# A change to a kernel

A Trainium2 kernel in raw Bass. Each change is traced through the code before it is run; then its result is given, and at the end why.

## The inputs

From the reference program:

~~~python
kernel_name = 'mk_metaformer_d2_conv_nhwc128_5f3189'
~~~

The reference program's inputs, by name, type and shape:

~~~text
x: float32 [64, 56, 56, 128]
L0_conv_qkv_weight: float32 [384, 128]
L0_conv_qkv_bias: float32 [384]
L0_conv_proj_weight: float32 [128, 128]
L0_conv_proj_bias: float32 [128]
L0_conv_rel_bias_table: float32 [169, 4]
L0_ffn_W: float32 [128, 128]
L0_ffn_V: float32 [128, 128]
L0_ffn_gamma: float32 [128]
L0_ffn_beta: float32 [128]
L1_conv_Wf: float32 [128, 128]
L1_conv_bf: float32 [128]
L1_conv_Wi: float32 [128, 128]
L1_conv_bi: float32 [128]
L1_conv_Wd: float32 [128, 128]
L1_conv_bd: float32 [128]
L1_conv_A_real: float32 [64, 7, 7]
L1_conv_A_imag: float32 [64, 7, 7]
L1_conv_B_real: float32 [64, 7, 7]
L1_conv_B_imag: float32 [64, 7, 7]
L1_ffn_gate_w: float32 [64, 128]
L1_ffn_gate_b: float32 [64]
L1_ffn_weight1: float32 [64, 129, 512]
L1_ffn_weight2: float32 [64, 513, 128]
~~~

## The kernel

This version passes the check below. Parts that the changes do not touch are left out, as marked.

~~~python
from contextlib import ExitStack
import numpy as np
import concourse.bass as bass
from concourse import mybir
ALU = mybir.AluOpType
ACT = mybir.ActivationFunctionType
AX = mybir.AxisListType
F32 = mybir.dt.float32
BF16 = mybir.dt.bfloat16
P = 128
C = 128
H = W = 56
S = H * W
T = 2 * W
NT = S // T
GT = 4
NG = NT // GT
WIN = 7
L = WIN * WIN
SHIFT = 3
NW = W // WIN
NH = 4
HD = C // NH
E = 64
HID = 512
OS = 8
TOPK = 8
class Image:
    def __init__(self, idx, half, par):
        self.idx, self.half, self.par = idx, half, par
    def step(self, n):
        idx, par = self.idx + n, (self.par + n) % 2
        half = self.half + (n - par + self.par) // 2
        return Image(idx, half, par)
def wait(eng, sem, value):
    if isinstance(value, int) and value <= 0:
        return
    eng.wait_ge(sem, value)
# ... lines 39 to 51 stand in the diff
                    x1_d, xh_d, gram):
    sems = []
    with ExitStack() as ctx:
        def sb(name, shape, dt=F32):
            return ctx.enter_context(nc.sbuf_tensor(name, shape, dt))
        def ps(name, shape):
            return ctx.enter_context(nc.psum_tensor(name, shape, F32))
        def sem(name):
            s = nc.alloc_semaphore(name)
            sems.append(s)
            return s
        XL = [sb(f"XL{i}", [T, NT, C]) for i in range(2)]
        XR = [sb(f"XR{i}", [T, NT, C]) for i in range(2)]
        XH = [sb(f"XH{i}", [T, NT, C + 1]) for i in range(2)]
        XT = [sb(f"XT{i}", [C, NW, NW, L]) for i in range(2)]
        OTs = [sb(f"OTs{i}", [C, H, W]) for i in range(2)]
        QT = [sb(f"QT{i}", [C, NW * L + 16]) for i in range(2)]
        KB = [sb(f"KB{i}", [C, NW, NH, L]) for i in range(2)]
        Vb = [sb(f"Vb{i}", [P, NW, 2, 66]) for i in range(2)]
        SS = [sb(f"SS{i}", [P, 16, L]) for i in range(2)]
        PP = [sb(f"PP{i}", [P, 4, NH, 64]) for i in range(2)]
        PT = [sb(f"PT{i}", [P, 4, 2, P]) for i in range(2)]
        On = [sb(f"On{i}", [P, 4, C]) for i in range(2)]
        BT = [sb(f"BT{i}", [P, 4, NH, L]) for i in range(2)]
        mx = [sb(f"mx{i}", [P, 16]) for i in range(2)]
        rc = sb("rc", [P, 2, 4, 2])
        wq = sb("wq", [C, 3 * C])
        wp = sb("wp", [C, C])
        ident = sb("ident", [P, P])
        shift = sb("shift", [T, 2, W])
        ones = sb("ones", [P, P])
        qkb = sb("qkb", [C, 3])
        qsb = sb("qsb", [C, 1])
        bvb = sb("bvb", [C, P])
        pbr = sb("pbr", [1, C])
        pbias = sb("pbias", [P, C])
        mk = sb("mk", [P, 4, L])
        rel = sb("rel", [P, NH, L])
        nhalf = sb("nhalf", [T, GT])
        epst = sb("epst", [T, 2, GT])
        st = sb("st", [T, GT, 6])
        mean = [sb(f"mean{i}", [T, GT]) for i in range(2)]
        var = [sb(f"var{i}", [T, GT]) for i in range(2)]
        tmp = sb("tmp", [T, 2, GT])
        rst = [sb(f"rst{i}", [T, GT]) for i in range(2)]
        st2 = sb("st2", [T, GT, 6])
# ... lines 98 to 103 stand in the diff
        pT = ps("pT", [P, 2, 512])
        pX = ps("pX", [P, 512])
        pG = pO[:, 0, 264:264 + C + 1]
        cst = sem("cst"); cst2 = sem("cst2"); ini = sem("ini"); relA = sem("relA")
        relB = sem("relB"); tab = sem("tab"); ctab = sem("ctab"); bvd = sem("bvd"); pbd = sem("pbd")
        pbd2 = sem("pbd2"); zer = sem("zer"); zer2 = sem("zer2"); qsd = sem("qsd"); sh_d = sem("sh_d")
        xl_ld = [sem(f"xl_ld{i}") for i in range(2)]
        xr_ld = [sem(f"xr_ld{i}") for i in range(2)]
        x1_st = [sem(f"x1_st{i}") for i in range(2)]
        xh_st = [sem(f"xh_st{i}") for i in range(2)]
        st_d = sem("st_d"); mo_d = sem("mo_d"); mo2_d = sem("mo2_d"); ag_d = sem("ag_d"); ep_d = sem("ep_d"); rs_d = sem("rs_d"); xn_d = sem("xn_d")
        xt_ps = sem("xt_ps"); xt_sb = sem("xt_sb")
        q_ps = sem("q_ps"); k_ps = sem("k_ps"); q_sb = sem("q_sb"); k_sb = sem("k_sb")
        s_ps = sem("s_ps"); s_add = sem("s_add"); s_mx = sem("s_mx"); s_sub = sem("s_sub"); p_sb = sem("p_sb")
        pt_ps = sem("pt_ps"); pt_sb = sem("pt_sb")
        v_ps = sem("v_ps"); v_sb = sem("v_sb")
# ... lines 120 to 126 stand in the diff
        PROJ = {0: [0, 1], 1: [2], 2: [3], 3: [4], 4: [5], 5: [6]}
        MOM = {s + 1: g for s, g in PROJ.items()}
        GRAM = {s + 2: g for s, g in PROJ.items()}
        UNITS = len(PROJ)
        def bodies(body, eng):
            body(Image(-1, -1, 1), False, False, True)
            body(Image(0, 0, 0), False, True, True)
            body(Image(1, 0, 1), True, True, True)
            if B > 4:
                body(Image(2, 1, 0), True, True, True)
                body(Image(3, 1, 1), True, True, True)
            if B > 6:
                with eng.Fori(0, (B - 6) // 2) as i:
                    body(Image(i * 2 + 4, i + 2, 0), True, True, True)
                    body(Image(i * 2 + 5, i + 2, 1), True, True, True)
            body(Image(B - 2, B // 2 - 1, 0), True, True, True)
            body(Image(B - 1, B // 2 - 1, 1), True, True, False)
            body(Image(B, B // 2, 0), True, False, False)
        block = ctx.enter_context(nc.Block())
        @block.sync
        def _(sp):
            sp.dma_start(wq[:], w_qkvT).then_inc(cst, 16)
            sp.dma_start(wp[:], w_projT).then_inc(cst, 16)
            sp.dma_start(ident[:], ident_d).then_inc(cst, 16)
            sp.dma_start(ones[:], ones_d).then_inc(cst, 16)
            sp.dma_start(qkb[:], qkv_bias.rearrange("(t c) -> c t", t=3), allow_slow_non_contiguous=True).then_inc(cst, 16)
            sp.dma_start(pbr[:], proj_bias.rearrange("(a c) -> a c", a=1)).then_inc(cst, 16)
            sp.dma_start(mk[:], mask).then_inc(cst, 16)
            for b in range(2):
                sp.dma_start(XL[b][:], tokens_of(x, b)).then_inc(xl_ld[b], 16)
            def body(m, prev, main, nxt):
                if main and (nxt or not isinstance(m.idx, int)) and not (isinstance(m.idx, int) and m.idx + 2 >= B):
                    wait(sp, xt_ps, m.idx * NG + NG)
                    sp.dma_start(XL[m.par][:], tokens_of(x, m.idx + 2)).then_inc(xl_ld[m.par], 16)
                if main:
                    wait(sp, x1_st[m.par], m.half * (16 * PIECES))
                    sp.dma_start(XR[m.par][:], tokens_of(x, m.idx)).then_inc(xr_ld[m.par], 16)
                if prev:
                    q = m.step(-1)
                    wait(sp, x1_sb, m.idx * NG)
                    sp.dma_start(tokens_of(x1_d, q.idx), XR[q.par][:]).then_inc(x1_st[q.par], 16)
                    wait(sp, xh_sb, m.idx * NG)
                    sp.dma_start(tokens_of(xh_d, q.idx), XH[q.par][:, :, 0:C]).then_inc(xh_st[q.par], 16)
            bodies(body, sp)
            for i in range(2):
                sp.wait_ge(x1_st[i], B // 2 * 16 * PIECES)
                sp.wait_ge(xh_st[i], B // 2 * 16 * PIECES)
        @block.gpsimd
        def _(pool):
            pool.memset(epst[:, 0, :], 1e-6)
            pool.memset(epst[:, 1, :], 1e-5)
            pool.memset(nhalf[:], -0.5).then_inc(zer2, 1)
            pool.wait_ge(zer2, 1)
            pool.wait_ge(zer, 1)
            for qy in range(WIN):
                for qx in range(WIN):
                    o = (WIN - 1 - qy) * (2 * WIN - 1) + WIN - 1 - qx
                    q = qy * WIN + qx
                    src = bass.AP(tensor=rel_table.tensor, offset=rel_table.offset + o,
                                  ap=[[1, 1], [(2 * WIN - 1) ** 2, NH], [2 * WIN - 1, WIN], [1, WIN]])
                    pool.dma_start(rel[q:q + 1, :, :].rearrange("p h (a b) -> p h a b", a=WIN), src).then_inc(relA, 16)
            pool.wait_ge(relA, 16 * L)
            pool.dma_start(rel[64:64 + L, :, :], rel[0:L, :, :]).then_inc(relB, 16)
            def powers(m, ep_sem, a_sem, r_sem, a, r, base):
                wait(pool, a_sem, base)
                pool.tensor_tensor(r, a, epst[:, m, :], ALU.add).then_inc(ep_sem, 1)
                wait(pool, ep_sem, base)
                pool.tensor_tensor(r, r, nhalf[:, 0:GT], ALU.pow).then_inc(r_sem, 1)
            def body(m, prev, main, nxt):
                n = m.step(1)
                g0 = m.idx * NW
                for wi in range(NW):
                    if nxt and wi < NG:
                        wait(pool, xn_d, n.idx * NG + max(wi - 1, 0))
                        powers(0, ep_d, ag_d, rs_d, var[wi % 2][:], rst[wi % 2][:], n.idx * NG + wi + 1)
                    if main:
                        pool.wait_ge(s_mx, g0 + wi + 1)
                        sv = SS[wi % 2]
                        pool.tensor_tensor(sv[:], sv[:], mx[wi % 2][:].unsqueeze(2).broadcast_to([P, 16, L]),
                                           ALU.subtract).then_inc(s_sub, 1)
                        if wi < NG:
                            if wi == 0:
                                pool.wait_ge(xr_ld[m.par], m.half * (16 * PIECES) + 16 * PIECES)
                                if isinstance(m.idx, int) and m.idx == 0:
                                    pool.wait_ge(pbd2, 1)
                            xr = XR[m.par][:, GT * wi:GT * wi + GT, :]
                            pool.tensor_tensor(xr, xr, pbias[0:T, :].unsqueeze(1).broadcast_to([T, GT, C]),
                                               ALU.add).then_inc(xr_b, 1)
                    if prev and wi in PROJ:
                        for k in PROJ[wi]:
# ... lines 217 to 224 stand in the diff
            for i in range(2):
                dve.memset(QT[i][:], 0.0)
                dve.memset(KB[i][:], 0.0)
                dve.memset(PP[i][:], 0.0)
                dve.memset(Vb[i][:], 0.0).then_inc(ini, 1)
            dve.memset(gram[:], 0.0)
            for i in range(2):
                w = dve.memset(XH[i][:, :, C:C + 1], 1.0)
            w.then_inc(g_z, 1)
            dve.memset(rel[:], 0.0).then_inc(zer, 1)
            dve.wait_ge(ini, 2)
            for i in range(2):
                dve.memset(Vb[i][0:64, :, :, 64:65], 1.0)
                dve.memset(Vb[i][64:P, :, :, 65:66], 1.0).then_inc(ini, 1)
            dve.wait_ge(cst, 16 * 7)
            dve.tensor_scalar(qsb[:], qkb[:, 0:1], float(HD) ** -0.5, None, ALU.mult).then_inc(qsd, 1)
            rows = ident[0:T, 0:T].rearrange("p (r w) -> p r w", r=2)
            dve.tensor_copy(shift[:, :, 0:W - SHIFT], rows[:, :, SHIFT:W])
            dve.tensor_copy(shift[:, :, W - SHIFT:W], rows[:, :, 0:SHIFT]).then_inc(sh_d, 1)
            dve.tensor_copy(bvb[:], qkb[:, 2:3].broadcast_to([C, P])).then_inc(bvd, 1)
            dve.wait_ge(pbd, 1)
            dve.tensor_copy(pbias[:], pV[:, 0:C]).then_inc(pbd2, 1)
            dve.wait_ge(relB, 16)
            for last in range(2):
# ... lines 249 to 261 stand in the diff
                for wi in range(NW):
                    g = g0 + wi
                    if nxt and wi < NG:
                        if wi == 0:
                            dve.wait_ge(xl_ld[n.par], n.half * (16 * PIECES) + 16 * PIECES)
                        wait(dve, rs_d, n.idx * NG + max(wi - 1, 0))
                        wait(dve, xn_d, n.idx * NG + max(wi - 1, 0))
                        stats(XL[n.par][:, GT * wi:GT * wi + GT, :], st, mean[wi % 2][:], var[wi % 2][:],
                              tmp[:, 0, :], st_d, mo_d, ag_d, n.idx * NG + wi + 1)
                    if nxt and wi >= 1:
                        k = wi - 1
                        dve.wait_ge(rs_d, n.idx * NG + k + 1)
                        for t in range(GT):
                            xv = XL[n.par][:, GT * k + t, :]
                            i = dve.tensor_scalar(xv, xv, mean[k % 2][:, t:t + 1], rst[k % 2][:, t:t + 1],
                                                  ALU.subtract, ALU.mult)
                        i.then_inc(xn_d, 1)
                    if main:
                        dve.wait_ge(s_ps, g + 1)
                        wait(dve, p_sb, g - 1)
                        if isinstance(m.idx, int) and g == 0:
                            dve.wait_ge(tab, 8)
                        dve.tensor_tensor(SS[wi % 2][:].rearrange("p (a b) l -> p a (b l)", a=2), pS[:, :, 0:8 * L],
                                          BT[wi == NW - 1][:].rearrange("p (a b) h l -> p a (b h l)", a=2),
                                          ALU.add).then_inc(s_add, 1)
                        dve.wait_ge(s_add, g + 1)
                        dve.tensor_reduce(mx[wi % 2][:], SS[wi % 2][:], AX.X, ALU.max).then_inc(s_mx, 1)
                    if prev and wi in GRAM:
                        u = q.idx * UNITS + list(GRAM).index(wi)
                        dve.wait_ge(g_ps, u + 1)
                        wait(dve, g_sb, u)
                        dve.tensor_tensor(gram[:], gram[:], pG, ALU.add).then_inc(g_sb, 1)
                    if main:
                        dve.wait_ge(v_ps, g + 1)
                        wait(dve, o_ps, g - 1)
                        for o in range(2):
                            i = dve.tensor_copy(Vb[wi % 2][64 * o:64 * o + L, :, :, HD * o:HD * o + HD],
                                                pV[64 * o:64 * o + L, :].rearrange("p (w a d) -> p w a d", w=NW, a=2))
                        i.then_inc(v_sb, 1)
                    if main and not (isinstance(m.idx, int) and g == 0) or (prev and wi == 0):
                        dve.wait_ge(o_ps, g)
                        wait(dve, on_sb, g - 1)
                        dve.reciprocal(rc[:], pO[:, :, 0:264].rearrange("p a (w e) -> p a w e", e=66)[:, :, :, 64:66]
                                       ).then_inc(r_sb, 1)
                        dve.wait_ge(r_sb, g)
                        wait(dve, ot_ps, g - 2)
                        for hp in range(2):
                            i = dve.tensor_tensor(
                                On[(wi + 1) % 2][:, :, 64 * hp:64 * hp + 64].rearrange("p w (h d) -> p w h d", h=2),
                                pO[:, hp, 0:264].rearrange("p (w e) -> p w e", e=66)[:, :, 0:64]
                                .rearrange("p w (h d) -> p w h d", h=2),
                                rc[:, hp, :, :].unsqueeze(3).broadcast_to([P, 4, 2, HD]), ALU.mult)
                        i.then_inc(on_sb, 1)
                    if prev and wi in PROJ:
                        for k in PROJ[wi]:
                            b = q.idx * NG + k
                            dve.wait_ge(pj_ps, b + 1)
                            dve.wait_ge(xr_b, q.idx * NG + NG)
                            n0 = GT * ORDER[k]
                            xv = XR[q.par][:, n0:n0 + GT, :]
                            dve.tensor_tensor(xv, pT[0:T, 1, :].rearrange("p (t c) -> p t c", t=GT), xv,
                                              ALU.add).then_inc(x1_sb, 1)
# ... lines 324 to 343 stand in the diff
        @block.scalar
        def _(act):
            act.wait_ge(qsd, 1)
            act.wait_ge(ini, 4)
            def turn(n, k):
                act.wait_ge(xt_ps, n.idx * NG + k + 1)
                wait(act, v_ps, (n.idx - 1) * NW)
                r0, r1 = 2 * GT * k, 2 * GT * (k + 1)
                cuts = [r0] + [r for r in range(r0 + 1, r1) if (r - SHIFT) % WIN == 0] + [r1]
                for h0, h1 in zip(cuts, cuts[1:]):
                    row, i0 = divmod((h0 - SHIFT) % H, WIN)
                    src = pX[:, W * (h0 - r0):W * (h1 - r0)].rearrange("c (r w k) -> c w r k", w=NW, k=WIN)
                    dst = XT[n.par][:, row, :, :].rearrange("c w (r k) -> c w r k", r=WIN)
                    i = act.copy(dst[:, :, i0:i0 + h1 - h0, :], src)
                i.then_inc(xt_sb, 1)
            def evacuate_qk(g, par):
                act.wait_ge(q_ps, g + 1)
                wait(act, s_ps, g - 1)
                act.activation(QT[par][:, 0:NW * L], pX[:, 0:NW * L], ACT.Identity, bias=qsb[:, 0:1],
                               scale=float(HD) ** -0.5).then_inc(q_sb, 1)
                act.wait_ge(k_ps, g + 1)
                for h in range(NH):
                    r = slice(HD * h, HD * h + HD)
                    i = act.activation(KB[par][r, :, h, :], pV[r, 0:NW * L].rearrange("c (w l) -> c w l", l=L),
                                       ACT.Identity, bias=qkb[r, 1:2])
                i.then_inc(k_sb, 1)
            def body(m, prev, main, nxt):
                n, q = m.step(1), m.step(-1)
                g0 = m.idx * NW
                for wi in range(NW):
                    g = g0 + wi
                    if main and wi + 1 < NW:
                        evacuate_qk(g + 1, (wi + 1) % 2)
                    elif wi == NW - 1 and nxt and main:
                        evacuate_qk(g + 1, 0)
                    if main and not (isinstance(m.idx, int) and g == 0) or (prev and wi == 0):
                        wait(act, o_ps, g - 2)
                        for a in range(2):
                            act.wait_ge(pt_ps, g * 2 - 1 + a)
                            act.copy(PT[(wi + 1) % 2][:, 2 * a:2 * a + 2, :, :].rearrange("p a b c -> p (a b c)"),
                                     pT[:, a, :]).then_inc(pt_sb, 1)
                    if nxt and wi >= 1:
                        turn(n, wi - 1)
                    if (main and not (isinstance(m.idx, int) and g < 2)) or (prev and wi < 2):
                        act.wait_ge(ot_ps, g - 1)
                        im, row = (q, NW - 2 + wi) if wi < 2 else (m, wi - 2)
                        wait(act, pj_ps, (im.idx - 1) * NG)
                        turned = pT[:, 0, :].rearrange("c (w e) -> c w e", w=NW)[:, :, 0:L].rearrange("c w (r k) -> c w r k", r=WIN)
                        r0 = WIN * row + SHIFT
                        for h0, a, e in ((r0, 0, min(WIN, H - r0)), (0, H - r0, WIN)):
                            if a < e:
                                dst = OTs[im.par][:, h0:h0 + e - a, :]
                                act.copy(dst[:, :, SHIFT:SHIFT + W - WIN].rearrange("c r (w k) -> c w r k", w=NW - 1),
                                         turned[:, 0:NW - 1, a:e, :])
# ... lines 398 to 403 stand in the diff
                        act.activation(PP[wi % 2][:].rearrange("p w h k -> p (w h) k")[:, :, 0:L], SS[wi % 2][:],
                                       ACT.Exp).then_inc(p_sb, 1)
                if nxt and not main:
                    evacuate_qk(0, 0)
            bodies(body, act)
        @block.tensor
        def _(pe):
            pe.wait_ge(cst, 16 * 7)
            pe.wait_ge(bvd, 1)
            pe.wait_ge(sh_d, 1)
            pe.wait_ge(g_z, 1)
            pe.matmul(pV[:, 0:C], bvb[:], wp[:], start=True, stop=False)
            pe.matmul(pV[:, 0:C], ones[0:1, :], pbr[:], start=False, stop=True).then_inc(pbd, 1)
            pe.wait_ge(pbd2, 1)
            def windows(im, wi):
                return XT[im.par][:, wi, :, :].rearrange("c w l -> c (w l)")
            def qk(im, wi, g, g_main=True):
                if wi != 2:
                    turned = im.idx * NG + (NG - 1 if wi == 0 and g_main else NG + max(wi - 2, 0))
                    pe.wait_ge(xt_sb, min(turned, B * NG) if isinstance(turned, int) else turned)
                wait(pe, q_sb, g)
                out = pX[:, 0:NW * L]
                pe.matmul(out, wq[:, 0:C], windows(im, wi), start=True, stop=True).then_inc(q_ps, 1)
                wait(pe, v_sb, g - 1)
                wait(pe, k_sb, g)
                out = pV[:, 0:NW * L]
                pe.matmul(out, wq[:, C:2 * C], windows(im, wi), start=True, stop=True).then_inc(k_ps, 1)
            def scores(g, par):
                pe.wait_ge(q_sb, g + 1)
                pe.wait_ge(k_sb, g + 1)
                wait(pe, s_add, g)
                for w in range(NW):
                    p, s = w // 2, w % 2
                    i = pe.matmul(pS[64 * s:64 * s + 64, p // 2, (p % 2) * NH * L:(p % 2 + 1) * NH * L],
                                  QT[par][:, w * L:w * L + 64], KB[par][:, w, :, :].rearrange("c h k -> c (h k)"),
                                  start=True, stop=True)
                i.then_inc(s_ps, 1)
            def turn_probs(g, par):
                pe.wait_ge(p_sb, g + 1)
                wait(pe, ot_sb, g - 1)
                for a in range(2):
# ... lines 445 to 458 left out
                                      wq[:, 2 * C:3 * C].rearrange("c (a b d) -> c a b d", a=2, b=2)[:, :, o, :],
                                      start=True, stop=True)
                i.then_inc(v_ps, 1)
            def turn_x(n, k, g):
                pe.wait_ge(xn_d, n.idx * NG + k + 1)
                wait(pe, xt_sb, n.idx * NG + k)
                wait(pe, q_sb, g)
                for t in range(GT):
                    i = pe.transpose(pX[:, T * t:T * t + T], XL[n.par][:, GT * k + t, :], shift[:].rearrange("p r w -> p (r w)"))
                i.then_inc(xt_ps, 1)
            def weigh(g, par):
                pe.wait_ge(pt_sb, g * 2 + 2)
                pe.wait_ge(v_sb, g + 1)
                wait(pe, on_sb, g)
                for hp in range(2):
                    for w in range(NW):
                        p, s = w // 2, w % 2
                        i = pe.matmul(pO[64 * s:64 * s + 64, hp, 66 * p:66 * p + 66],
                                      PT[par][:, p, hp, 64 * s:64 * s + 64], Vb[par][:, w, hp, :],
                                      start=True, stop=True)
                i.then_inc(o_ps, 1)
            def turn_out(g, par, last_pt):
                pe.wait_ge(on_sb, g + 1)
                wait(pe, pt_sb, last_pt)
                wait(pe, ot_sb, g)
                for p in range(4):
                    i = pe.transpose(pT[:, 0, P * p:P * p + P], On[par][:, p, :], ident[:])
                i.then_inc(ot_ps, 1)
            def body(m, prev, main, nxt):
                n, q = m.step(1), m.step(-1)
                g0 = m.idx * NW
                for wi in range(NW):
                    g = g0 + wi
                    k_issued = main and (wi + 1 < NW or nxt)
                    if main and wi + 1 < NW:
                        qk(m, wi + 1, g + 1)
                    elif main and nxt:
                        qk(n, 0, g + 1)
                    if main:
                        scores(g, wi % 2)
                    if prev and wi in GRAM:
                        pe.wait_ge(xh_sb, q.idx * NG + GRAM[wi][-1] + 1)
                        wait(pe, on_sb, g - 1 if main else g0)
                        tiles = [GT * ORDER[k] + t for k in GRAM[wi] for t in range(GT)]
                        for t in tiles:
                            i = pe.matmul(pG, XH[q.par][:, t, 0:C], XH[q.par][:, t, :], start=t == tiles[0],
                                          stop=t == tiles[-1], skip_group_check=True)
                        i.then_inc(g_ps, 1)
                    first = isinstance(m.idx, int) and m.idx == 0
                    older = (main and not (first and wi == 0)) or (prev and wi == 0)
                    if older:
                        done = (m.idx - 1) * NG + (PROJ[min(wi - 1, 5)][-1] + 1 if wi else 0)
                        wait(pe, x1_sb, done)
                        turn_probs(g - 1, (wi + 1) % 2)
                    if main:
                        values(m, wi, g, k_issued)
                    if nxt and wi >= 1:
                        turn_x(n, wi - 1, g + 2 if main else 0)
                    if older:
                        wait(pe, g_sb, (m.idx - 1) * UNITS + sum(s <= wi for s in GRAM))
                        weigh(g - 1, (wi + 1) % 2)
                    if (main and not (first and wi < 2)) or (prev and wi < 2):
                        turn_out(g - 2, wi % 2, g * 2 if main else g0 * 2)
                    if prev and wi in PROJ:
                        for j, k in enumerate(PROJ[wi]):
                            b = q.idx * NG + k
                            if j == 0:
                                last = max(NW - 1 if ORDER[i] in (0, NG - 1) else (2 * GT * ORDER[i] + GT) // WIN
                                           for i in PROJ[wi])
                                pe.wait_ge(ot_sb, q.idx * NW + last + 1)
                                pe.wait_ge(pt_sb, (g if main else g0) * 2)
                            wait(pe, x1_sb, b)
                            for t in range(GT):
                                n0 = GT * ORDER[k] + t
                                i = pe.matmul(pT[0:T, 1, C * t:C * t + C],
                                              OTs[q.par][:, 2 * n0:2 * n0 + 2, :].rearrange("c a b -> c (a b)"), wp[:],
                                              start=True, stop=True)
                            i.then_inc(pj_ps, 1)
                if nxt and not main:
                    qk(n, 0, 0, False)
            bodies(body, pe)
    nc.clear_and_free_semaphores(sems)
    nc.all_engine_barrier()
def scan_phase(nc, B, x1_d, xh_d, gram, w_ffnT, v_ffnT, gamma, beta, w_gates, b_gates, dft, kernA, kernB,
               ident_d, ones_d, x3_d):
    NO = B // OS
# ... lines 545 to 550 left out
    HC = C // 2
    with ExitStack() as ctx:
        def sb(name, shape, dt=F32):
            return ctx.enter_context(nc.sbuf_tensor("s_" + name, shape, dt))
        def ps(name, shape):
            return ctx.enter_context(nc.psum_tensor("s_" + name, shape, F32))
        def sem(name):
            return ctx.enter_context(nc.semaphore("s_" + name))
# ... lines 559 to 571 left out
        half = {n: sb(n, [T, OS, HC]) for n in ("t0", "d0", "t1", "d1", "t2", "d2", "q0", "q1", "q2")}
# ... lines 573 to 591 left out
        mean = sb("mean", [T, OS])
        var = sb("var", [T, OS])
        tmp = sb("tmp", [T, OS])
# ... lines 595 to 612 left out
        g_ps = sem("g_ps"); g_sb = sem("g_sb"); sp_d = sem("sp_d")
# ... lines 614 to 649 left out
        def _(sp):
# ... lines 651 to 673 left out
            def body(j, prep, scan, conv, late):
                n, c = j.step(1), j.step(-1)
                for s in range(SLOTS):
# ... lines 677 to 688 left out
                    if there:
                        t_, b_ = (c.idx * T - T, OS * (NO - 1)) if s == 0 else (c.idx * T, OS * (s - 1))
                        sp.dma_start(x3_d[b_:b_ + OS, bass.ds(t_, T), :].rearrange("b t c -> t b c"),
# ... lines 692 to 697 left out
        def _(pool):
# ... lines 699 to 711 left out
            def body(j, prep, scan, conv, late):
                c = j.step(-1)
                for s in range(SLOTS):
# ... lines 715 to 727 left out
                    if conv and s < NO:
# ... lines 729 to 731 left out
                        pool.tensor_tensor(rst[:], var[:], epst[:, 0:OS], ALU.add).then_inc(ep_d, 1)
# ... lines 733 to 768 left out
        def _(dve):
# ... lines 770 to 774 left out
            dve.tensor_tensor(bres[:, 0, :], brow, bhi[:, 0, :], ALU.subtract).then_inc(bres_d, 1)
# ... lines 776 to 778 left out
            dve.tensor_tensor(bres[:, 1, :], bres[:, 0, :], bhi[:, 1, :], ALU.subtract).then_inc(splt, 1)
# ... lines 780 to 794 left out
            dve.scalar_tensor_tensor(fld[3], pG[2][:, 0:C], 1e-5, fld[1], ALU.add, ALU.subtract).then_inc(dch, 1)
# ... lines 796 to 802 left out
            dve.tensor_tensor(fld[0], bet, fld[0], ALU.subtract).then_inc(dch, 1)
# ... lines 804 to 813 left out
            t0, d0, t1, d1, t2, d2, q0, q1, q2, c1, c2 = (half[n][:] for n in (
                "t0", "d0", "t1", "d1", "t2", "d2", "q0", "q1", "q2", "q2", "t2"))
            def body(j, prep, scan, conv, late):
                c = j.step(-1)
                for s in range(SLOTS):
# ... lines 819 to 838 left out
                    if there:
                        dve.wait_ge(g_sb, o * OS + OS)
# ... lines 841 to 864 left out
                    if conv and s < NO:
# ... lines 866 to 873 left out
                        moments(dve, st, mean[:], var[:], tmp[:], mo_d, oc * 2, ag_d)
# ... lines 875 to 881 left out
                    if conv and s < NO:
# ... lines 883 to 885 left out
                        for i in range(OS):
                            w = dve.tensor_scalar(XN[:, i, :], x2[:, i, :], mean[:, i:i + 1], rst[:, i:i + 1],
                                                  ALU.subtract, ALU.mult)
# ... lines 889 to 892 left out
                    if there:
                        did(dve.scalar_tensor_tensor(q1, q1, -0.25, d1, ALU.add, ALU.subtract))
# ... lines 895 to 898 left out
                        did(dve.scalar_tensor_tensor(c1, q2, -0.25, d2, ALU.add, ALU.subtract))
                    if there:
# ... lines 901 to 905 left out
                        did(dve.scalar_tensor_tensor(q1, q1, 1.0, c2, ALU.add, ALU.subtract))
                        after(16)
                        did(dve.tensor_tensor(c2, c2, d1, ALU.add))
                        did(dve.scalar_tensor_tensor(q0, q0, -0.25, d0, ALU.add, ALU.subtract))
# ... lines 910 to 915 left out
                        did(dve.scalar_tensor_tensor(q0, q0, 1.0, c2, ALU.add, ALU.subtract))
# ... lines 917 to 957 left out
        def _(act):
# ... lines 959 to 961 left out
            t0, d0, t1, d1, t2, d2, q0, q1, q2, c1, c2 = (half[n][:] for n in (
                "t0", "d0", "t1", "d1", "t2", "d2", "q0", "q1", "q2", "q2", "t2"))
            def body(j, prep, scan, conv, late):
                n, c = j.step(1), j.step(-1)
                for s in range(SLOTS):
# ... lines 967 to 971 left out
                    for k in range(K):
                        if scan:
# ... lines 974 to 977 left out
                            act.activation(U[j.par][:, t, :], pW[t // R % 2][:, B * (t % R):B * (t % R) + B], ACT.Tanh,
                                           bias=zb[:, 0:1], scale=0.5).then_inc(u_sb, 1)
# ... lines 980 to 985 left out
                        if there and k == 1:
                            needs(3)
                            act.activation(t1, t0, ACT.Square).then_inc(am, 1)
                            act.activation(q0, t0, ACT.Square, bias=cols[0:T, 1:2]).then_inc(am, 1)
# ... lines 990 to 995 left out
                        if scan and s == SLOTS - 2 and k == 3:
                            act.wait_ge(mag_d, j.idx + 1)
                            act.activation(sc_[:], sa[:], ACT.Tanh, scale=0.5).then_inc(th_d, 1)
                        if there and k == 5:
                            needs(8)
                            act.activation(q1, t1, ACT.Square, bias=cols[0:T, 1:2]).then_inc(am, 1)
                            act.activation(t2, t1, ACT.Square).then_inc(am, 1)
                        if conv_s and k == 5:
                            for a, bank in enumerate((pN, pX)):
                                act.wait_ge(n_ps, oc * 2 + a + 1)
                                wait(act, g_ps, oc * OS)
                                act.copy(XNT[:, Q * a:Q * a + Q, :].rearrange("c b t -> c (b t)"),
                                         bank[:, 0:Q * T]).then_inc(n_sb, 1)
                        if there and k == 6:
                            needs(9)
                            act.activation(q2, t2, ACT.Square, bias=cols[0:T, 1:2]).then_inc(am, 1)
                        if there and k == K - 1:
                            needs(23)
                            act.activation(t1, c2, ACT.Identity, bias=cols[0:T, 0:1], scale=-1.0).then_inc(am, 1)
                        if conv_s and k > K - OS:
                            for i in range(k - (K - OS) - 1, OS if k == K - 1 else k - (K - OS)):
                                act.wait_ge(g_ps, oc * OS + i + 1)
# ... lines 1018 to 1020 left out
                                act.activation(TG[s % 2][:, i, :], pG[i % 3][0:T, 0:2 * C], ACT.Tanh, scale=0.5)
                                act.copy(Z[:, i, :], pG[i % 3][0:T, 2 * C:3 * C]).then_inc(g_sb, 1)
                    if conv_s:
                        act.wait_ge(g_sb, oc * OS + OS)
                        act.activation(Dl[:], Z[:], ACT.Abs).then_inc(sp_d, 1)
                        act.wait_ge(sp_d, oc * 3 + 1)
                        act.activation(Dl[:], Dl[:], ACT.Exp, scale=-1.0).then_inc(sp_d, 1)
                        act.wait_ge(sp_d, oc * 3 + 2)
                        act.activation(Dl[:], Dl[:], ACT.Ln, bias=cols[0:T, 0:1]).then_inc(sp_d, 1)
            chunks(body, act)
        @block.tensor
        def _(pe):
# ... lines 1033 to 1055 left out
            def body(j, prep, scan, conv, late):
# ... lines 1057 to 1059 left out
                for s in range(SLOTS):
                    oc = c.idx * NO + s
                    conv_s = conv and s < NO
                    for k in range(K):
# ... lines 1064 to 1104 left out
                        if conv_s and k >= K - OS:
                            for i in (k - (K - OS),):
                                if i % Q == 0:
                                    pe.wait_ge(n_sb, oc * 2 + i // Q + 1)
                                wait(pe, g_sb, oc * OS + max(i - 2, 0))
                                pe.matmul(pG[i % 3][0:T, 0:3 * C], XNT[:, i, :], wg[:], start=True, stop=False,
                                          skip_group_check=True)
                                pe.matmul(pG[i % 3][0:T, 0:3 * C], ones3[:], b3[:], start=False, stop=True,
                                          skip_group_check=True).then_inc(g_ps, 1)
            chunks(body, pe)
def expert_phase(nc, B, x3_d, gate_wT, gate_b, w1, b1, w2, ident_d, ones_d, wm_d, po_d, ox_d, out):
    NP = B // 2
    G = GT * T
    with ExitStack() as ctx:
        def sb(name, shape, dt=F32):
            return ctx.enter_context(nc.sbuf_tensor("e_" + name, shape, dt))
        def ps(name, shape):
            return ctx.enter_context(nc.psum_tensor("e_" + name, shape, F32))
        def sem(name):
            return ctx.enter_context(nc.semaphore("e_" + name))
# ... lines 1125 to 1137 left out
        with ExitStack() as rt:
            def sb(name, shape, dt=F32):
                return rt.enter_context(nc.sbuf_tensor("r_" + name, shape, dt))
            def ps(name, shape):
                return rt.enter_context(nc.psum_tensor("r_" + name, shape, F32))
            def sem(name):
                return rt.enter_context(nc.semaphore("r_" + name))
# ... lines 1145 to 1157 left out
            mean = [sb(f"mean{o}", [T, NT]) for o in range(2)]
            var = [sb(f"var{o}", [T, NT]) for o in range(2)]
            tmp = sb("tmp", [T, NT])
# ... lines 1161 to 1202 left out
            def _(pool):
# ... lines 1204 to 1206 left out
                def body(m, one, two):
                    if one:
                        for o in range(2):
# ... lines 1210 to 1212 left out
                            pool.tensor_tensor(rst[o][:], var[o][:], epst[:], ALU.add).then_inc(ep_d, 1)
                            pool.wait_ge(ep_d, b + 1)
                            pool.tensor_tensor(rst[o][:], rst[o][:], nhalf[:], ALU.pow).then_inc(rs_d, 1)
                    if two:
                        pool.wait_ge(er_d, m.idx)
                        pool.tensor_tensor(Ex[:], Ex[:], Lr[:], ALU.subtract).then_inc(df_d, 1)
                pairs(body, pool)
            @block.vector
            def _(dve):
                def body(m, one, two):
# ... lines 1223 to 1227 left out
                    for o in range(2):
                        b = m.idx * 2 + o
                        if one:
                            dve.wait_ge(x_ld[m.par][o], m.half * 16 + 16)
# ... lines 1232 to 1241 left out
                        if one:
# ... lines 1243 to 1245 left out
                            moments(dve, st, mean[o][:], var[o][:], tmp[:], mo_d, b * 2, ag_d)
# ... lines 1247 to 1249 left out
                    if one:
                        for o in range(2):
                            b = m.idx * 2 + o
                            dve.wait_ge(rs_d, b + 1)
                            for t in range(NT):
                                v = X[m.par][o][:, t, :]
                                w = dve.tensor_scalar(v, v, mean[o][:, t:t + 1], rst[o][:, t:t + 1], ALU.subtract,
# ... lines 1257 to 1274 left out
            def _(act):
                act.wait_ge(cst, 80)
                def body(m, one, two):
                    if two:
# ... lines 1279 to 1284 left out
                        act.activation(Ex[:], lg[:], ACT.Exp, bias=nm[:, 0:1], accum_out=zs[:, 0:1]).then_inc(ex_d, 1)
                        act.wait_ge(lr_d, q + 1)
                        act.activation(Lr[:], Lr[:], ACT.Exp, bias=nm[:, 0:1]).then_inc(er_d, 1)
                    if one:
                        for k in range(NG):
# ... lines 1290 to 1296 left out
                            act.activation(Lg[m.par][:, G * k:G * k + G], pL[k % 2][:, 0:G], ACT.Identity,
                                           bias=gb[:, 0:1]).then_inc(l_sb, 1)
# ... lines 1299 to 1337 left out
        with ExitStack() as ex:
            def sb(name, shape, dt=F32):
                return ex.enter_context(nc.sbuf_tensor("x_" + name, shape, dt))
            def ps(name, shape):
                return ex.enter_context(nc.psum_tensor("x_" + name, shape, F32))
            def sem(name):
                return ex.enter_context(nc.semaphore("x_" + name))
# ... lines 1345 to 1384 left out
            def _(pe):
                pe.wait_ge(po_ld, 16)
                def body(m, one, two):
                    if one:
                        pe.wait_ge(w_ld[m.par], m.half * 64 + 64)
# ... lines 1390 to 1404 left out
            def _(act):
                def body(m, one, two):
                    if one:
                        act.wait_ge(h_ps, m.idx + 1)
                        wait(act, z_ps, m.idx - 1)
                        for k in range(NH4):
                            w = act.activation(Hs[m.par][:, k, :], pH[m.par][:, B * k:B * k + B], ACT.Gelu,
                                               bias=B1[m.par][:, k:k + 1])
# ... lines 1413 to 1415 left out
            def _(dve):
                def body(m, one, two):
                    if two:
# ... lines 1419 to 1421 left out
                        wait(dve, ox_st[p], q.half * 16)
# ... lines 1423 to 1433 left out
        with ExitStack() as sc:
            def sb(name, shape, dt=F32):
                return sc.enter_context(nc.sbuf_tensor("c_" + name, shape, dt))
            def ps(name, shape):
                return sc.enter_context(nc.psum_tensor("c_" + name, shape, F32))
            def sem(name):
                return sc.enter_context(nc.semaphore("c_" + name))
# ... lines 1441 to 1457 left out
            def _(sp):
                def body(m):
# ... lines 1460 to 1464 left out
                    wait(sp, o_st[m.par], m.half * 32)
# ... lines 1466 to 1480 left out
            def _(pe):
                def body(m):
                    pe.wait_ge(w_ld[m.par], m.half * 32 + 32)
# ... lines 1484 to 1495 left out
            def _(dve):
                def body(m):
                    for o in range(2):
                        dve.wait_ge(x_ld[m.par][o], m.half * 16 + 16)
# ... lines 1500 to 1570 left out
~~~

## The check

Each version is built for the chip and then run in the instruction-level simulator with its race detector on. The run must end, and the outputs must be finite and agree with the reference within bounds. A version can fail by a data race, a semaphore race, a deadlock, NaN or inf, wrong values, a read of memory that it has not written, or a refusal by the build. The simulator fills memory that was never written with NaN and refuses most reads of bytes that still belong to an earlier tile.

## Change 1, to the kernel above

~~~diff
--- before.py
+++ after.py
@@ -39,13 +39,13 @@
 def tokens_of(dram, b):
     return dram[bass.ds(b, 1)].rearrange("a (n r) w c -> (a r w) n c", r=2)
 PIECES = 1
-def moments(dve, halves, mean, var, tmp, sem, base, done):
+def moments(dve, halves, mean, var, tmp, sem, base, done, sign=0.5):
     dve.tensor_tensor(mean, halves[:, :, 1], halves[:, :, 4], ALU.add)
     dve.tensor_tensor(tmp, halves[:, :, 1], halves[:, :, 4], ALU.subtract)
     dve.tensor_tensor(var, halves[:, :, 2], halves[:, :, 5], ALU.add).then_inc(sem, 1)
     dve.wait_ge(sem, base + 1)
     dve.scalar_tensor_tensor(tmp, tmp, 0.25, tmp, ALU.mult, ALU.mult)
-    dve.tensor_scalar(mean, mean, 0.5, None, ALU.mult).then_inc(sem, 1)
+    dve.tensor_scalar(mean, mean, sign, None, ALU.mult).then_inc(sem, 1)
     dve.wait_ge(sem, base + 2)
     dve.scalar_tensor_tensor(var, var, 1.0 / C, tmp, ALU.mult, ALU.add).then_inc(done, 1)
 def attention_phase(nc, B, x, w_qkvT, qkv_bias, w_projT, proj_bias, rel_table, mask, ident_d, ones_d,
@@ -98,6 +98,7 @@
         mean2 = sb("mean2", [T, NG, GT])
         var2 = sb("var2", [T, NG, GT])
         rs2 = sb("rs2", [T, NG, GT])
+        nm2 = sb("nm2", [T, NG, GT])
         pS = ps("pS", [P, 2, 512])
         pO = ps("pO", [P, 2, 512])
         pV = ps("pV", [P, 512])
@@ -120,7 +121,7 @@
         o_ps = sem("o_ps"); r_sb = sem("r_sb"); on_sb = sem("on_sb")
         ot_ps = sem("ot_ps"); ot_sb = sem("ot_sb")
         xr_b = sem("xr_b"); pj_ps = sem("pj_ps"); x1_sb = sem("x1_sb")
-        st2_d = sem("st2_d"); ag2_d = sem("ag2_d"); ep2_d = sem("ep2_d"); rs2_d = sem("rs2_d"); xh_sb = sem("xh_sb")
+        st2_d = sem("st2_d"); ag2_d = sem("ag2_d"); ep2_d = sem("ep2_d"); rs2_d = sem("rs2_d"); pw2_d = sem("pw2_d"); xh_sb = sem("xh_sb")
         g_ps = sem("g_ps"); g_sb = sem("g_sb"); g_z = sem("g_z")
         N_CST = 9
         ORDER = [1, 2, 3, 4, 5, 0, 6]
@@ -217,8 +218,10 @@
                             b = (m.idx - 1) * NG + k
                             if k < NG:
                                 wait(pool, xh_sb, b + 1 - NG)
-                            powers(1, ep2_d, ag2_d, rs2_d, var2[:, k, :],
+                            powers(1, ep2_d, ag2_d, pw2_d, var2[:, k, :],
                                    rs2[:, k, :], b + 1)
+                            pool.wait_ge(pw2_d, b + 1)
+                            pool.tensor_tensor(nm2[:, k, :], mean2[:, k, :], rs2[:, k, :], ALU.mult).then_inc(rs2_d, 1)
             bodies(body, pool)
         @block.vector
         def _(dve):
@@ -249,13 +252,13 @@
                 for p in range(4):
                     mm = mk[:, 2 * last + (p == 3), :].unsqueeze(1).broadcast_to([P, NH, L])
                     dve.tensor_tensor(BT[last][:, p, :, :], rel[:], mm, ALU.add).then_inc(tab, 1)
-            def stats(xv, s_, m_, v_, t_, s_sem, mo_sem, a_sem, base):
+            def stats(xv, s_, m_, v_, t_, s_sem, mo_sem, a_sem, base, sign=0.5):
                 wait(dve, a_sem, base - 1)
                 for t in range(GT):
                     i = dve.bn_stats(s_[:, t, :], xv[:, t, :])
                 i.then_inc(s_sem, 1)
                 wait(dve, s_sem, base)
-                moments(dve, s_, m_, v_, t_, mo_sem, (base - 1) * 2, a_sem)
+                moments(dve, s_, m_, v_, t_, mo_sem, (base - 1) * 2, a_sem, sign)
             def body(m, prev, main, nxt):
                 n, q = m.step(1), m.step(-1)
                 g0 = m.idx * NW
@@ -324,20 +327,7 @@
                             dve.wait_ge(x1_sb, b + 1)
                             wait(dve, rs2_d, b + 1 - NG)
                             wait(dve, xh_sb, b + 1 - NG)
-                            stats(xv, st2, mean2[:, k, :], var2[:, k, :], tmp[:, 1, :], st2_d, mo2_d, ag2_d, b + 1)
-                    if prev and wi in MOM:
-                        for k in MOM[wi]:
-                            b = q.idx * NG + k
-                            dve.wait_ge(rs2_d, b + 1)
-                            if k == 0:
-                                wait(dve, xh_st[q.par], q.half * (16 * PIECES))
-                                wait(dve, g_ps, (q.idx - 1) * UNITS)
-                            for t in range(GT):
-                                n0 = GT * ORDER[k] + t
-                                i = dve.tensor_scalar(XH[q.par][:, n0, 0:C], XR[q.par][:, n0, :],
-                                                      mean2[:, k, t:t + 1], rs2[:, k, t:t + 1],
-                                                      ALU.subtract, ALU.mult)
-                            i.then_inc(xh_sb, 1)
+                            stats(xv, st2, mean2[:, k, :], var2[:, k, :], tmp[:, 1, :], st2_d, mo2_d, ag2_d, b + 1, -0.5)
             dve.wait_ge(g_z, 1)
             bodies(body, dve)
             dve.wait_ge(g_sb, B * UNITS)
@@ -398,6 +388,17 @@
                                 act.copy(dst[:, :, SHIFT + W - WIN:W], turned[:, NW - 1, a:e, 0:WIN - SHIFT])
                                 i = act.copy(dst[:, :, 0:SHIFT], turned[:, NW - 1, a:e, WIN - SHIFT:WIN])
                         i.then_inc(ot_sb, 1)
+                    if prev and wi in MOM:
+                        for k in MOM[wi]:
+                            act.wait_ge(rs2_d, q.idx * NG + k + 1)
+                            if k == 0:
+                                wait(act, xh_st[q.par], q.half * (16 * PIECES))
+                                wait(act, g_ps, (q.idx - 1) * UNITS)
+                            for t in range(GT):
+                                n0 = GT * ORDER[k] + t
+                                i = act.activation(XH[q.par][:, n0, 0:C], XR[q.par][:, n0, :], ACT.Identity,
+                                                   bias=nm2[:, k, t:t + 1], scale=rs2[:, k, t:t + 1])
+                            i.then_inc(xh_sb, 1)
                     if main:
                         act.wait_ge(s_sub, g + 1)
                         wait(act, pt_ps, g * 2 - 2)
~~~

### Trace

1. The hunks, in order.
- `moments` gains `sign=0.5`; the mean is scaled by `sign`.
- New SBUF tensor `nm2` [112, 7, 4] fp32.
- New semaphore `pw2_d`.
- Pool: `powers` now increments `pw2_d`. A new multiply writes `nm2[:, k, :]` from `mean2` and `rs2` and increments `rs2_d`.
- `stats` passes `sign` on.
- DVE: the second `stats` call uses -0.5. The `MOM` block is removed (waits on `rs2_d`, `xh_st`, `g_ps`; writes of `XH`; `xh_sb` increments).
- ACT: the same block is added as Identity activations, `bias=nm2`, `scale=rs2`, incrementing `xh_sb`.

2. Values. `mean2` becomes -0.5·(m1+m2) = -mean. `tmp` is built from the difference of the halves and does not use `sign`, so `var2` is unchanged. The Trainium skill (ScalarE: Activation LUTs) gives func(scale·in + bias), with scale and bias allowed as per-partition pointers. The result is x·rs − mean·rs = (x − mean)·rs. The first `stats` call and the printed `moments` calls of the later phases take the default 0.5. The arithmetic agrees up to rounding.

3. Space and legality. `nm2` is 7·4·4 = 112 bytes per partition, and one semaphore is added. The Pool multiply and the activation have SBUF fp32 operands only, all starting at partition 0 with 112 partitions. `nm2[:, k, :]` is written by Pool before the `rs2_d` increment that ACT waits for, so no unwritten byte is read.

4. Pool's new multiply: are its inputs ready? `mean2[:, k]` is written by DVE with `.then_inc(sem, 1)` on `mo2_d`, followed by `dve.wait_ge(sem, base + 2)`, then the `var` write that increments `ag2_d`. Pool's `wait(pool, a_sem, base)` with base b+1 covers both. `rs2` comes from Pool itself and `pool.wait_ge(pw2_d, b + 1)` closes that read. Counts: one increment each of `pw2_d` and `rs2_d` per k, b = 0..6 for image 0, 7..13 for image 1, up to 7B−1. The wait b+1 names exactly one increment.

5. Reuse of `mean2`, `rs2`, `nm2` one image later. DVE rewrites `mean2[:, k]` after `wait(dve, rs2_d, b + 1 - NG)`; for b = 7 that is `rs2_d` ≥ 1, now the multiply that read `mean2[:, 0]`. Pool rewrites `rs2` and `nm2` after `wait(pool, xh_sb, b + 1 - NG)`. `xh_sb` is incremented by the last of four activations, and the Trainium skill (PSUM — Partial Sum Buffer) lists the ScalarE queue as strict FIFO. Both overwrites follow their readers.

6. ACT reads `XR[q.par][:, n0, :]`. DVE's add increments `x1_sb`, then `dve.wait_ge(x1_sb, b + 1)`, `stats`, `ag2_d`, Pool, `rs2_d`, ACT's wait. Read after write holds.

7. The moved read of `XR` against its reload. In body m, SP runs `wait(sp, x1_st[m.par], m.half * 16)` and loads `XR[m.par]`. For m = 2 it overwrites the data of image 0, which ACT reads in body 1. `x1_st` only follows `x1_sb`, which precedes those reads. But SP's body 1 ends with `wait(sp, xh_sb, m.idx * NG)` = 7, all seven groups of image 0, and the load of body 2 is issued after that wait. For m = B−1 the earlier wait is (B−2)·7, covering image B−3. The reload is ordered. The store to `x1_d` is only a concurrent read.

8. ACT writes `XH[q.par]`. Earlier readers are the store and the Gram matmuls of image q−2. The wait on `xh_st[q.par]` is `q.half * 16`: for q = 2 it is 16, the store of image 0. The wait on `g_ps` is (q−1)·6: for q = 2 it is 6, all six units of image 0. Both sit at k = 0 and block ACT's later groups too. Column C, set by the DVE memset, is a different byte range. PE waits `xh_sb` ≥ q·7 + `GRAM[wi][-1]` + 1, and the count remains seven per image, from one engine.

9. Can the new placement close a cycle? `PROJ` slots are 0..5, `MOM` 1..6, `GRAM` 2..7. ACT's block in slot wi needs `rs2_d` from Pool's slot wi−1. That needs `s_mx` ≥ g (window g−1), `ag2_d` from DVE's slot wi−1, and `xh_sb` of the previous image. DVE's `stats` in slot wi−1 needs `pj_ps` from PE's slot wi−1, which waits on `ot_sb` ≥ q·8 + last + 1 and `pt_sb` ≥ 2(g−1). The `pt_sb` copies are in ACT's slot wi−1.
- Slot 0, ORDER 1, 2: last = max(12//7, 20//7) = 2, done in the previous body.
- Slot 1, ORDER 3: last = 4. Slot 2, ORDER 4: last = 5. Both previous body.
- Slot 3, ORDER 5: last = 6, row 6 written in ACT's slot 0.
- Slots 4 and 5, ORDER 0, 6: last = 7, written in ACT's slot 1 before the new block.
All lie earlier in ACT's stream than the block that depends on them.

10. Other waits upstream of that chain. PE's slot wi−1 also waits on `q_sb`/`k_sb` (ACT at the start of slot wi−1 or earlier), `p_sb` of window g−2 (ACT slot wi−2), and `xh_sb` for `GRAM[wi−1]` = `MOM[wi−2]`, ACT slot wi−2. `turn_x` waits on `xt_sb` from ACT's slot wi−2. DVE's slot wi−1 waits on `xr_b` ≥ q·7+7 from the previous body. Nothing from ACT's slot wi is required. The waits inside `values` and `turn_probs` are partly in the left-out lines 445 to 458.

11. Downstream: ACT's Exp of window g now comes after the block; PE needs it in slot wi+1, and needs `xh_sb` of `MOM[wi]` in slot wi+1. Both are only delayed. The `xh_st` wait for q = 2, in ACT's body 3, needs the store SP issued at the end of body 1. The `g_ps` wait needs PE's body 1. In the last body (prev only) ACT does rows 6, 7 in slots 0, 1 and the block in slots 1..6, fed by the same chain.

12. Waits that left DVE. The `rs2_d` ≥ b+1 wait used to order DVE after Pool's work on group k. DVE's remaining access to `var2[:, k]` and `mean2[:, k]` in the next image keeps `rs2_d` ≥ b+1−7, which follows Pool's read of `var2` through `ep2_d` and `pw2_d`. `st2` and `tmp[:, 1]` are guarded by `wait(dve, a_sem, base - 1)`. DVE no longer touches `XH[..., 0:C]`, so the `xh_st` and `g_ps` waits protected nothing else there; `pG` has its own `g_ps` wait. Each count that others wait on (`ag2_d`, `x1_sb`) is ordered by its own waits.

13. Weighing. No fault was found in values, counts, ordering or progress. The riskiest new access is ACT's read of `XR[q.par]` against SP's reload two images later, closed by `wait(sp, xh_sb, m.idx * NG)` ahead of the next load in SP's stream. The version is expected to pass.

Verdict before the run: it passes the check (chance of passing: 88 in 100).

### Result

The version failed with a data race.

~~~text
PsumBankConflict: PSUM bank conflict (core 0): DVE READ(pO) and the earlier PE WRITE(pO) both use PSUM bank 2, partitions 0-31, and nothing orders them: the earlier instruction is PE instruction #32998 and engine DVE is only synchronized with PE instructions through #32990.
Prior Instruction I-13102 :  PE Matmult out=[dt.float32@pO_set+264:[[1024, 128], [1, 129]]] in=[dt.float32@XH1_set+1935:[[3612, 112], [1, 129]], dt.float32@XH1_set+1935:[[3612, 112], [1, 128]]] start_tensor_calc=False stop_tensor_calc=True tile_size=(128, 128) tile_position=(0, 0)  update:S[g_ps]++1
Current Instruction I-4977 : DVE TensorTensor wait:S[g_sb]>=378 out=[dt.float32@gram_set:[[129, 128], [1, 129]]] in=[dt.float32@gram_set:[[129, 128], [1, 129]], dt.float32@pO_set+264:[[1024, 128], [1, 129]]] op=AluOpType.add  update:S[g_sb]++1
~~~

## Trying a fix

The DVE add waits for `g_sb` 378 = 63·6, so it takes unit 0 of image 63, in slot 2 of the last body. The PE write reads `XH1` at 1935 = 15·129: tile 15, `ORDER` 3, k = 2, unit 1, in slot 3. PE #32990 ends unit 0; four projection and four Gram matmuls give #32998. With `main` false, `older` holds only in slot 0, so the `g_sb` wait before `weigh` is absent here. Formerly PE's `xh_sb` wait needed the removed DVE `MOM` block, which followed the slot 2 `gram` add. ACT now increments `xh_sb`, and that order is lost. Every unit must wait for the previous unit's add. A wait before the first Gram matmul covers slots 3 to 7 alike and keeps `MOM` on ACT.

~~~diff
--- before.py
+++ after.py
@@ -501,4 +501,5 @@
                         pe.wait_ge(xh_sb, q.idx * NG + GRAM[wi][-1] + 1)
                         wait(pe, on_sb, g - 1 if main else g0)
+                        wait(pe, g_sb, q.idx * UNITS + list(GRAM).index(wi))
                         tiles = [GT * ORDER[k] + t for k in GRAM[wi] for t in range(GT)]
                         for t in tiles:
~~~

Unit u of `pG` now starts only at `g_sb` ≥ u, after DVE's add of unit u−1. That add needs only `g_ps` ≥ u, given by PE one slot earlier, so no cycle appears. In main bodies the wait before `weigh` already implies this count. No memory or semaphore is added. The other reads and writes moved by the change keep printed waits; a fault later in the last body remains the small risk. Chance of passing: 93 in 100.

The patched version passed the check.

The pass confirms that the missing order was PE's next write after DVE's previous `gram` add; the patched version was not run on a chip. The patch cures the fault and keeps the `XH` block on ACT; in the last body, PE gives up starting a Gram unit before the previous add is done. The forecast's "needs only `g_ps` ≥ u" is false: the add of unit u−1 also waits for `g_sb` ≥ u−1 and follows DVE's earlier waits in its stream. Its "one slot earlier" is false for unit 0 of an image: the unit before it is the previous image's last, which PE issues in slot 7 of the body before.

## Why change 1 failed

Order is needed both ways on a reused PSUM region: the read after the write, and the next write after the read. Before the change the second order held in the last body through DVE's queue order, because the `xh_sb` increment stood behind the same slot's add. ACT's chain reaches back only to DVE's previous slot.

The rule comes from the message and agrees with the Trainium skill (PSUM — Partial Sum Buffer): two engines on one bank × quadrant at once raise `PSUM_COLLISION`. A chip is exposed too: in the reported order unit 378 is lost and unit 379 added twice, counting units over all images (not run).

The trace in hindsight. Step 12 said "`pG` has its own `g_ps` wait". That wait orders DVE's read after PE's write, not PE's next write after the read. The step listed the waits that left DVE but not the increment that left with them.

Step 8 accepted `xh_sb` because "the count remains seven per image, from one engine", assuming that a wait on it still meant the same.

Step 11's "Both are only delayed" was false for `xh_sb` in the last body: there its increment no longer follows the same slot's `gram` add and can come before it. The step visited the last body only for progress. Running slots 2 and 3 of that body would have shown that PE's waits ahead of slot 3's Gram matmuls (`xh_sb`, `on_sb`, `ot_sb`, `pt_sb`, `x1_sb`) cover nothing of DVE's slot 2. Step 13's "No fault" in ordering was therefore false. In the patched version the wait on `g_sb` supplies that order.

To carry over. When a block that increments a semaphore moves to another engine, list for each waiter what the old engine's earlier instructions had finished by that increment, reads of reused PSUM included. Check each such order in the prologue and epilogue bodies, where conditional waits drop out.
